# A change to a kernel

A Trainium2 kernel in Tile for eight cores. Each change is traced through the code before it is run; then its result is given, and at the end why.

## The inputs

From the reference program:

~~~python
kernel_name = 'mk_hybrid_d1_jaxref_r8_8713a9'
~~~

The reference program's inputs, by name, type and shape, before any split over the cores:

~~~text
L0_attn_a_x: bfloat16 [8, 256, 128]
L0_attn_a_Wq: bfloat16 [128, 128]
L0_attn_a_bq: bfloat16 [128]
L0_attn_a_Wk: bfloat16 [128, 128]
L0_attn_a_bk: bfloat16 [128]
L0_attn_a_Wv: bfloat16 [128, 128]
L0_attn_a_bv: bfloat16 [128]
L0_attn_a_Wo: bfloat16 [128, 128]
L0_attn_a_bo: bfloat16 [128]
L0_attn_b_W_K: bfloat16 [16, 64, 128]
L0_attn_b_W_Q: bfloat16 [16, 64, 128]
L0_attn_b_W_V: bfloat16 [16, 64, 128]
L0_attn_b_W_O: bfloat16 [128, 1024]
L0_ffn_centroids: bfloat16 [8, 128]
L0_ffn_ln_g: bfloat16 [8, 128]
L0_ffn_ln_b: bfloat16 [8, 128]
L0_ffn_w1: bfloat16 [8, 512, 128]
L0_ffn_b1: bfloat16 [8, 512]
L0_ffn_w2: bfloat16 [8, 128, 512]
L0_ffn_b2: bfloat16 [8, 128]
~~~

## The kernel

This version passes the check below.

~~~python
import contextlib
import math
import concourse.bass as bass
import concourse.tile as tile
from concourse import mybir
from concourse.masks import make_identity
BF = mybir.dt.bfloat16
F32 = mybir.dt.float32
U32 = mybir.dt.uint32
ALU = mybir.AluOpType
AF = mybir.ActivationFunctionType
AX = mybir.AxisListType
ET = mybir.EngineType
EPS = 1e-5
OFFS = [0, 1, 2, 4, 8, 16, 32, 64, 128]
CADD = 0.125
def input_shard_spec():
    return {"L0_attn_a_x": (("core_a", "core_b", "hbm"), None, None)}
def kernel(tc, ins, outs):
    nc = tc.nc
    I = {k.replace("L0_", ""): v[:] for k, v in ins.items()}
    with contextlib.ExitStack() as st:
        cp = st.enter_context(tc.sbuf_pool(name="cp", bufs=1))
        wp = st.enter_context(tc.sbuf_pool(name="wp", bufs=2))
        pp = st.enter_context(tc.psum_pool(name="pp", bufs=1))
        def big(name):
            return pp.tile([128, 512], F32, name=name, tag="big", bufs=5)
        def accp(name):
            return pp.tile([128, 512], F32, name=name, tag="acc", bufs=2)
        def tpp(name):
            return pp.tile([128, 512], F32, name=name, tag="tp", bufs=1)
        x0 = cp.tile([128, 2, 128], BF, name="x0")
        wa = cp.tile([128, 4, 128], BF, name="wa")
        rows = cp.tile([27, 128], BF, name="rows")
        b1r = cp.tile([128, 512], BF, name="b1r")
        wk = cp.tile([128, 4, 256], BF, name="wk")
        wq = cp.tile([128, 4, 256], BF, name="wq")
        won = cp.tile([128, 1024], BF, name="won")
        bo = cp.tile([1, 128], BF, name="bo")
        b2 = cp.tile([8, 128], BF, name="b2")
        idn = cp.tile([128, 128], BF, name="idn")
        nc.vector.memset(b1r[:], 0.0)
        nc.scalar.preload_act_table_set("natural_log_exp_and_others")
        nc.sync.dma_start(out=x0[:], in_=I["attn_a_x"][0].rearrange("(p c) d -> p c d", c=2))
        nc.scalar.dma_start(out=wa[:, 1, :], in_=I["attn_a_Wk"])
        nc.sync.dma_start(out=wa[:, 0, :], in_=I["attn_a_Wq"])
        nc.scalar.dma_start(out=wa[:, 2, :], in_=I["attn_a_Wv"])
        make_identity(nc, idn[:])
        for i, k in enumerate(["bq", "bk", "bv"]):
            nc.gpsimd.dma_start(out=rows[24 + i : 25 + i, :], in_=I["attn_a_" + k].unsqueeze(0))
        nc.gpsimd.dma_start(out=wq[:], in_=I["attn_b_W_Q"].rearrange("(j g) (p l) d -> (g p) j (l d)", g=4, l=2))
        nc.sync.dma_start(out=rows[0:8, :], in_=I["ffn_ln_g"])
        nc.sync.dma_start(out=rows[8:16, :], in_=I["ffn_ln_b"])
        nc.sync.dma_start(out=rows[16:24, :], in_=I["ffn_centroids"])
        nc.sync.dma_start(out=wk[:], in_=I["attn_b_W_K"].rearrange("(j g) (p l) d -> (g p) j (l d)", g=4, l=2))
        nc.sync.dma_start(out=wa[:, 3, :], in_=I["attn_a_Wo"])
        nc.sync.dma_start(out=b1r[0:8, :], in_=I["ffn_b1"])
        w1T = cp.tile([128, 8, 512], BF, name="w1T")
        for hf in range(2):
            nc.sync.dma_start_transpose(
                out=w1T[:, 4 * hf : 4 * hf + 4].rearrange("d e f -> d (e f)"),
                in_=I["ffn_w1"].rearrange("e f d -> (e f) d")[2048 * hf : 2048 * hf + 2048],
            )
        nc.sync.dma_start(out=bo[:], in_=I["attn_a_bo"].unsqueeze(0))
        nc.sync.dma_start(out=b2[:], in_=I["ffn_b2"])
        nc.sync.dma_start(out=won[:], in_=I["attn_b_W_O"])
        w2T = cp.tile([128, 4, 8, 128], BF, name="w2T")
        for c in range(4):
            nc.sync.dma_start_transpose(
                out=w2T[:, c].rearrange("f e d -> f (e d)"),
                in_=I["ffn_w2"].rearrange("e d f -> (e d) f")[:, c * 128 : (c + 1) * 128],
            )
        wvT = cp.tile([128, 1024], BF, name="wvT")
        nc.sync.dma_start_transpose(out=wvT[:], in_=I["attn_b_W_V"].rearrange("i h d -> (i h) d"))
        woT = cp.tile([128, 8, 128], BF, name="woT")
        idf = cp.tile([128, 128], F32, name="idf")
        sel = cp.tile([128, 8, 16, 8], BF, name="sel")
        bones = cp.tile([128, 16], BF, name="bones")
        ones1 = cp.tile([1, 128], BF, name="ones1")
        iota8 = cp.tile([128, 8], F32, name="iota8")
        kpad = cp.tile([128, 384], BF, name="kpad")
        vpad = cp.tile([128, 384], BF, name="vpad")
        vaug = cp.tile([128, 2, 16, 66], BF, name="vaug")
        wz = cp.tile([128, 512], BF, name="wz")
        cadd = cp.tile([128, 1], F32, name="cadd")
        eb = cp.tile([128, 8, 128], BF, name="eb")
        ex = cp.tile([128, 2, 10, 16], F32, name="ex")
        vec = cp.tile([128, 27], F32, name="vec")
        qv = cp.tile([128, 8], F32, name="qv")
        G = cp.tile([128, 8, 128], BF, name="G")
        waT = cp.tile([128, 4, 128], BF, name="waT")
        w1s = cp.tile([128, 8, 4, 128], BF, name="w1s")
        aT = cp.tile([128, 16, 128], BF, name="aT")
        gT = vec[:, 0:8]
        bT = vec[:, 8:16]
        centT = vec[:, 16:24]
        vqkv = vec[:, 24:27]
        def warm(n, pool=tpp, N=512):
            if n:
                pw = pool("pwarm")
                for _ in range(n):
                    nc.tensor.matmul(pw[:, 0:N], lhsT=wz[:, 0:128], rhs=wz[:, 0:N], start=True, stop=True)
        st.enter_context(tc.manual_schedule(engines={ET.PE, ET.Pool, ET.DVE, ET.Activation}))
        nc.vector.memset(wz[:], 0.0)
        nc.vector.memset(kpad[:, 0:128], 0.0)
        nc.vector.memset(vpad[:, 0:128], 0.0)
        nc.vector.memset(ones1[:], 1.0)
        nc.vector.memset(cadd[:], CADD)
        for e in range(8):
            nc.vector.memset(iota8[:, e : e + 1], float(e))
        nc.vector.tensor_copy(idf[:], idn[:])
        with nc.allow_low_precision("0/1 sums"):
            nc.vector.tensor_reduce(bones[:], idn[:].rearrange("p (h d) -> p h d", d=8), axis=AX.X, op=ALU.add)
        nc.gpsimd.memset(ex[:, :, 9, :], 256.0 - 9.0)
        nc.gpsimd.memset(vaug[:, :, :, 64:66], 1.0)
        nc.gpsimd.tensor_scalar(
            eb[:],
            idn[:, 0:8].unsqueeze(2).to_broadcast([128, 8, 128]),
            1.0 / (128 * CADD),
            1.0,
            op0=ALU.mult,
            op1=ALU.mult,
        )
        def stats(srcs, nm):
            s6 = wp.tile([128, 2, 6], F32, name="s6" + nm, tag="s6")
            mv = wp.tile([128, 2, 2], F32, name="mv" + nm, tag="mv")
            for c in range(2):
                nc.vector.bn_stats(s6[:, c, :], srcs[c])
            for c in range(2):
                nc.vector.bn_aggr(mv[:, c, :], s6[:, c, :])
            return mv
        def rsq(dst, src):
            nc.scalar.activation(dst, src, AF.Ln)
            nc.scalar.activation(dst, dst, AF.Exp, scale=-0.5)
        def norm(dst, srcs, mv, r):
            for c in range(2):
                nc.vector.tensor_scalar(
                    dst[:, c, :], srcs[c], mv[:, c, 0:1], r[:, c : c + 1], op0=ALU.subtract, op1=ALU.mult
                )
        def norm2(dst, srcs, mv, r):
            nb = wp.tile([128, 1], F32, name="nb", tag="nb")
            nc.vector.scalar_tensor_tensor(nb[:], mv[:, 1, 0:1], -1.0, r[:, 1:2], op0=ALU.mult, op1=ALU.mult)
            nc.vector.tensor_scalar(
                dst[:, 0, :], srcs[0], mv[:, 0, 0:1], r[:, 0:1], op0=ALU.subtract, op1=ALU.mult
            )
            nc.scalar.activation(dst[:, 1, :], srcs[1], AF.Identity, bias=nb[:], scale=r[:, 1:2])
        def to_feature(dst, src, nm):
            dv = dst[:].rearrange("d (p c) -> d c p", c=2)
            for c in range(2):
                p = big("pt" + nm)
                pb = p[:].bitcast(BF)
                nc.tensor.transpose(pb[:, 0:128], src[:, c, :], idn[:])
                if c == 0:
                    nc.vector.tensor_copy(dv[:, 0, :], pb[:, 0:128])
                else:
                    nc.scalar.activation(dv[:, 1, :], pb[:, 0:128], AF.Copy)
        def ln_norm(srcs, nm):
            mv = stats(srcs, nm)
            r = wp.tile([128, 2], F32, name="r" + nm, tag="r")
            nc.vector.tensor_scalar_add(r[:], mv[:, :, 1], EPS)
            rsq(r[:], r[:])
            xb = wp.tile([128, 2, 128], BF, name="xb" + nm, tag="xb")
            norm2(xb, srcs, mv, r)
            return xb
        def prep_A():
            pas = [big("pA") for _ in range(4)]
            for j in range(4):
                for l in range(2):
                    for g in range(4):
                        nc.tensor.matmul(
                            pas[g][:, j * 128 : (j + 1) * 128],
                            lhsT=wq[32 * g : 32 * g + 32, j, l * 128 : (l + 1) * 128],
                            rhs=wk[32 * g : 32 * g + 32, j, l * 128 : (l + 1) * 128],
                            start=(l == 0),
                            stop=(l == 1),
                            tile_position=(32 * g, 0),
                        )
            return pas
        def evac_A(pas, g):
            nc.scalar.activation(
                aT[:].rearrange("p (j g) b -> p g j b", g=4)[:, g], pas[g][:].rearrange("p (a b) -> p a b", a=4), AF.Copy
            )
        def prep_W(e):
            p = big("pW")
            nc.tensor.matmul(p[:], lhsT=G[:, e, :], rhs=w1T[:, e, :], start=True, stop=False)
            nc.tensor.matmul(p[:], lhsT=eb[:, e, :], rhs=b1r[:], start=False, stop=True)
            return p
        def evac_W(p, e, eng):
            d = w1s[:, e].rearrange("d c f -> d (c f)")
            if eng == "a":
                nc.scalar.activation(d, p[:], AF.Copy)
            else:
                nc.vector.tensor_copy(d, p[:])
        def prep_wo(g, eng):
            p = big("pwo")
            pb = p[:].bitcast(BF)
            for i in range(4):
                nc.tensor.transpose(
                    pb[:, i * 128 : (i + 1) * 128], won[:, (4 * g + i) * 128 : (4 * g + i + 1) * 128], idn[:]
                )
            d = woT[:, 4 * g : 4 * g + 4].rearrange("p a b -> p (a b)")
            if eng == "a":
                nc.scalar.activation(d, pb[:, 0:512], AF.Copy)
            else:
                nc.vector.tensor_copy(d, pb[:, 0:512])
        def attn_a():
            x = [x0[:, c, :] for c in range(2)]
            warm(7)
            pw = big("pw")
            pwb = pw[:].bitcast(BF)
            for i in (1, 0, 2):
                nc.tensor.transpose(pwb[:, i * 128 : (i + 1) * 128], wa[:, i, :], idn[:])
            xb = ln_norm(x, "a")
            xT = wp.tile([128, 256], BF, name="xTa", tag="xT")
            dv = xT[:].rearrange("d (p c) -> d c p", c=2)
            for c in range(2):
                p = big("pta")
                pb = p[:].bitcast(BF)
                nc.tensor.transpose(pb[:, 0:128], xb[:, c, :], idn[:])
                nc.vector.tensor_copy(dv[:, c, :], pb[:, 0:128])
            nc.scalar.activation(waT[:, 0:3].rearrange("p a b -> p (a b)"), pwb[:, 0:384], AF.Copy)
            pvc = big("pvec")
            pvb = pvc[:].bitcast(BF)
            nc.tensor.transpose(pvb[:, 0:27], rows[:], idn[0:27, 0:27])
            nc.vector.tensor_copy(vec[:], pvb[:, 0:27])
            pk = accp("pk")
            nc.tensor.matmul(pk[:, 0:256], lhsT=waT[:, 1, :], rhs=xT[:], start=True, stop=True)
            pq = accp("pq")
            nc.tensor.matmul(pq[:, 0:256], lhsT=waT[:, 0, :], rhs=xT[:], start=True, stop=True)
            pv = tpp("pv")
            nc.tensor.matmul(pv[:, 0:256], lhsT=waT[:, 2, :], rhs=xT[:], start=True, stop=True)
            nc.vector.tensor_scalar(qv[:], bT, 8.0 / 128, 0.0, op0=ALU.mult, op1=ALU.add)
            nc.vector.scalar_tensor_tensor(qv[:], gT, -1.0 / 128, qv[:], op0=ALU.mult, op1=ALU.add)
            q = wp.tile([128, 256], BF, name="q", tag="q")
            nc.scalar.activation(kpad[:, 128:384], pk[:, 0:256], AF.Identity, bias=vqkv[:, 1:2])
            nc.vector.tensor_scalar(q[:], pq[:, 0:256], vqkv[:, 0:1], 1.0 / math.sqrt(8.0), op0=ALU.add, op1=ALU.mult)
            vsum = wp.tile([128, 1], F32, name="vsum", tag="vsum")
            nc.scalar.activation(vpad[:, 128:384], pv[:, 0:256], AF.Identity, bias=vqkv[:, 2:3], accum_out=vsum[:])
            pas = prep_A()
            def mkG(e, eng):
                eng.tensor_scalar(G[:, e, :], idn[:], gT[:, e : e + 1], qv[:, e : e + 1], op0=ALU.mult, op1=ALU.add)
            mkG(0, nc.gpsimd)
            prod = wp.tile([128, 9, 256], BF, name="prod", tag="prod", bufs=1)
            order = [0, 2, 3, 4, 5, 6, 1, 7, 8]
            for i in order:
                o = OFFS[i]
                eng = nc.gpsimd if i in (7, 8) else nc.vector
                eng.tensor_mul(prod[:, i, :], q[:], kpad[:, 128 - o : 384 - o])
            for e in (1, 2, 3, 4):
                mkG(e, nc.gpsimd)
            nc.gpsimd.tensor_copy(
                sel[:], idn[:].rearrange("p (o h) -> p o h", o=8).unsqueeze(3).to_broadcast([128, 8, 16, 8])
            )
            for e in (5, 6, 7):
                mkG(e, nc.vector)
            for g in range(3):
                evac_A(pas, g)
            ps = tpp("ps")
            s4 = ps[:, 0:288].rearrange("p (c o h) -> p c o h", c=2, o=9)
            warm(2, accp, 256)
            for n, i in enumerate(order):
                if n:
                    warm(1, accp, 128)
                for c in range(2):
                    nc.tensor.matmul(
                        s4[:, c, i, :],
                        lhsT=prod[:, i, :].rearrange("d (p c) -> d c p", c=2)[:, c, :],
                        rhs=bones[:],
                        start=True,
                        stop=True,
                    )
            nc.scalar.activation(ex[:, :, 0:9, :], s4, AF.Exp)
            evac_A(pas, 3)
            pws = []
            for e in range(2):
                pws.append(prep_W(e))
            pw = tpp("pwo_a")
            nc.tensor.transpose(pw[:].bitcast(BF)[:, 0:128], wa[:, 3, :], idn[:])
            pws.append(prep_W(2))
            evac_W(pws[0], 0, "a")
            evac_W(pws[1], 1, "a")
            nc.scalar.activation(waT[:, 3, :], pw[:].bitcast(BF)[:, 0:128], AF.Copy)
            po = [accp("po0"), accp("po1")]
            for c in range(2):
                nc.tensor.matmul(po[c][:, 0:128], lhsT=idn[:], rhs=x0[:, c, :], start=True, stop=False)
                nc.tensor.matmul(po[c][:, 0:128], lhsT=ones1[:], rhs=bo[:], start=False, stop=False)
            z = wp.tile([128, 2, 16], F32, name="z", tag="z")
            nc.vector.tensor_reduce(z[:], ex[:].rearrange("p c o h -> p c h o"), axis=AX.X, op=ALU.add)
            nc.vector.reciprocal(z[:], z[:])
            w = wp.tile([128, 2, 10, 16], BF, name="w", tag="w")
            for c in range(2):
                nc.vector.scalar_tensor_tensor(
                    w[:, c, 0:9, :],
                    ex[:, c, 0:9, :],
                    -1.0,
                    z[:, c, :].unsqueeze(1).to_broadcast([128, 9, 16]),
                    op0=ALU.add,
                    op1=ALU.mult,
                )
            nc.scalar.activation(w[:, :, 9, :], z[:], AF.Copy)
            evac_W(pws[2], 2, "a")
            pts = [tpp("ptw0"), big("ptw1"), big("ptw2")]
            ptb = [p[:].bitcast(BF) for p in pts]
            for c in range(2):
                nc.tensor.transpose(ptb[c][:, 0:128], w[:, c, 0:8, :].rearrange("p o h -> p (o h)"), idn[:])
            for c in range(2):
                nc.tensor.transpose(
                    ptb[2][0:32, c * 128 : (c + 1) * 128],
                    w[:, c, 8:10, :].rearrange("p o h -> p (o h)"),
                    idn[:],
                )
            wT = wp.tile([128, 256], BF, name="wT", tag="wT")
            wT2 = wp.tile([32, 256], BF, name="wT2", tag="wT2")
            wTv = wT[:].rearrange("d (p c) -> d c p", c=2)
            nc.vector.tensor_copy(wTv[:, 0, :], ptb[0][:, 0:128])
            nc.scalar.activation(wTv[:, 1, :], ptb[1][:, 0:128], AF.Copy)
            nc.scalar.activation(
                wT2[:].rearrange("d (p c) -> d c p", c=2),
                ptb[2][0:32, 0:256].rearrange("d (c p) -> d c p", c=2),
                AF.Copy,
            )
            wv = wp.tile([128, 10, 256], BF, name="wv", tag="wv", bufs=1)
            for j in (2, 0, 3, 1, 4):
                pb = big("pb")
                pb9 = big("pb9") if j == 4 else None
                for h in range(2):
                    i = 2 * j + h
                    if i < 8:
                        nc.tensor.matmul(
                            pb[:, h * 256 : (h + 1) * 256],
                            lhsT=sel[:, i].rearrange("p h d -> p (h d)"),
                            rhs=wT[:],
                            start=True,
                            stop=True,
                        )
                    else:
                        nc.tensor.matmul(
                            (pb9 if h else pb)[:, 0:256],
                            lhsT=sel[0:32, i - 8].rearrange("p h d -> p (h d)"),
                            rhs=wT2[:],
                            start=True,
                            stop=True,
                        )
                if j in (1, 2, 3):
                    bcs = wp.tile([128, 512], BF, name="bcs", tag="bcs", bufs=3)
                    nc.scalar.activation(bcs[:], pb[:], AF.Copy)
                for h in range(2):
                    i = 2 * j + h
                    src = pb[:, h * 256 : (h + 1) * 256]
                    if i == 9:
                        nc.scalar.activation(wv[:, i, :], pb9[:, 0:256], AF.Copy, scale=vsum[:])
                        continue
                    o = OFFS[i]
                    if j in (1, 2, 3):
                        src = bcs[:, h * 256 : (h + 1) * 256]
                    eng = nc.gpsimd if i in (5, 7) else nc.vector
                    eng.tensor_mul(wv[:, i, :], src, vpad[:, 128 - o : 384 - o])
            pws.append(prep_W(3))
            for i in (4, 0, 1, 5, 6, 2, 3, 9, 7, 8):
                for c in range(2):
                    nc.tensor.matmul(
                        po[c][:, 0:128],
                        lhsT=wv[:, i, :].rearrange("d (p c) -> d c p", c=2)[:, c, :],
                        rhs=waT[:, 3, :],
                        start=False,
                        stop=(i == 8),
                    )
            for e in range(4, 8):
                pws.append(prep_W(e))
            evac_W(pws[3], 3, "a")
            evac_W(pws[4], 4, "a")
            x1 = cp.tile([128, 2, 128], F32, name="x1")
            return x1, [po[c][:, 0:128] for c in range(2)], pws
        def ffn(x, srcs, nm, odt, pws=None):
            s6 = wp.tile([128, 2, 6], F32, name="s6" + nm, tag="s6")
            mv = wp.tile([128, 2, 2], F32, name="mv" + nm, tag="mv")
            r4 = wp.tile([128, 2, 2], F32, name="r4" + nm, tag="r4")
            for c in range(2):
                nc.vector.bn_stats(s6[:, c, :], srcs[c])
            for c in range(2):
                nc.vector.bn_aggr(mv[:, c, :], s6[:, c, :])
                nc.vector.tensor_scalar(
                    r4[:, c, 0:1], mv[:, c, 1:2], 1.0 + EPS, EPS * EPS, op0=ALU.mult, op1=ALU.add
                )
                nc.vector.tensor_scalar_add(r4[:, c, 1:2], mv[:, c, 1:2], EPS)
                rsq(r4[:, c, :], r4[:, c, :])
            if pws is not None:
                evac_W(pws[5], 5, "a")
            else:
                warm(8)
            xb = wp.tile([128, 2, 128], BF, name="xb" + nm, tag="xb")
            xT = wp.tile([128, 2, 128], BF, name="xT" + nm, tag="xT")
            xh = wp.tile([128, 2, 128], F32, name="xh" + nm, tag="xh")
            acc = wp.tile([128, 2, 128], F32, name="acc" + nm, tag="acc")
            xhT = wp.tile([128, 256], F32, name="xhT" + nm, tag="xhT")
            xo = cp.tile([128, 2, 128], odt, name="xo" + nm)
            sl = wp.tile([128, 2, 8], F32, name="sl" + nm, tag="sl")
            slb = wp.tile([128, 2, 8], BF, name="slb" + nm, tag="slb")
            mx = wp.tile([128, 2, 8], F32, name="mx" + nm, tag="mx")
            al = wp.tile([128, 2], F32, name="al" + nm, tag="al")
            ix = wp.tile([128, 2, 8], U32, name="ix" + nm, tag="ix")
            ixf = wp.tile([128, 2], F32, name="ixf" + nm, tag="ixf")
            slT = wp.tile([8, 256], BF, name="slT" + nm, tag="slT")
            aff = wp.tile([128, 2, 8], F32, name="aff" + nm, tag="aff")
            hs = {}
            py = {}
            def nrm(dst, c, k):
                nc.vector.tensor_scalar(
                    dst[:, c, :], srcs[c], mv[:, c, 0:1], r4[:, c, k : k + 1], op0=ALU.subtract, op1=ALU.mult
                )
            def tr(c):
                p = big("pt" + nm)
                pb = p[:].bitcast(BF)
                nc.tensor.transpose(pb[:, 0:128], xb[:, c, :], idn[:])
                return pb[:, 0:128]
            def l1(hf, e, eng="a"):
                h = wp.tile([128, 4, 128], BF, name=f"h{hf}{e}" + nm, tag="h", bufs=4)
                ph = big("ph")
                for c in range(4):
                    nc.tensor.matmul(
                        ph[:, c * 128 : (c + 1) * 128], lhsT=w1s[:, e, c, :], rhs=xT[:, hf, :], start=True, stop=True
                    )
                hd = h[:].rearrange("p a b -> p (a b)")
                if eng == "d":
                    nc.vector.tensor_scalar_max(hd, ph[:], 0.0)
                else:
                    nc.scalar.activation(hd, ph[:], AF.Relu)
                hs[hf, e] = h
            def l2(hf, e):
                h = hs.pop((hf, e))
                if e % 4 == 0:
                    py[hf, e // 4] = accp("py")
                p = py[hf, e // 4]
                for c in range(4):
                    nc.tensor.matmul(
                        p[:, (e % 4) * 128 : (e % 4 + 1) * 128],
                        lhsT=h[:, c, :],
                        rhs=w2T[:, c, e, :],
                        start=(c == 0),
                        stop=(c == 3),
                    )
            def comb(hf, e, dst=None):
                p = py[hf, e // 4]
                nc.vector.scalar_tensor_tensor(
                    (acc if dst is None else dst)[:, hf, :],
                    p[:, (e % 4) * 128 : (e % 4 + 1) * 128],
                    sl[:, hf, e : e + 1],
                    acc[:, hf, :],
                    op0=ALU.mult,
                    op1=ALU.add,
                )
            def comb4(hf, g, dst=None):
                t4 = wp.tile([128, 4, 128], F32, name="t4" + nm, tag="t4")
                nc.vector.tensor_tensor(
                    t4[:],
                    py[hf, g][:].rearrange("p (a b) -> p a b", a=4),
                    sl[:, hf, 4 * g : 4 * g + 4].unsqueeze(2).to_broadcast([128, 4, 128]),
                    op=ALU.mult,
                )
                nc.gpsimd.tensor_add(t4[:, 0:2, :], t4[:, 0:2, :], t4[:, 2:4, :])
                nc.gpsimd.tensor_add(t4[:, 0, :], t4[:, 0, :], t4[:, 1, :])
                nc.gpsimd.tensor_add((acc if dst is None else dst)[:, hf, :], acc[:, hf, :], t4[:, 0, :])
            nrm(xb, 0, 0)
            nrm(xb, 1, 0)
            p0 = tr(0)
            nc.vector.tensor_scalar_add(xT[:, 0, :], p0, CADD)
            p1 = tr(1)
            nc.scalar.activation(xT[:, 1, :], p1, AF.Identity, bias=cadd[:])
            l1(0, 0)
            nrm(xh, 0, 1)
            nrm(xh, 1, 1)
            ptx = tpp("ptx" + nm)
            l1(0, 1, "d")
            for c in range(2):
                nc.tensor.transpose(ptx[:, c * 128 : (c + 1) * 128], xh[:, c, :], idf[:])
            nc.scalar.activation(xhT[:], ptx[:, 0:256], AF.Copy)
            l1(0, 2)
            pa = tpp("pa" + nm)
            for c in range(2):
                nc.tensor.matmul(
                    pa[:, c * 8 : (c + 1) * 8],
                    lhsT=xhT[:, c * 128 : (c + 1) * 128],
                    rhs=centT,
                    start=True,
                    stop=True,
                )
            for c in range(2):
                nc.scalar.activation(x[:, c, :], srcs[c], AF.Copy)
            nc.gpsimd.tensor_add(acc[:], x[:], xh[:])
            nc.vector.tensor_copy(aff[:].rearrange("p c e -> p (c e)"), pa[:, 0:16])
            for c in range(2):
                nc.vector.max(mx[:, c, :], aff[:, c, :])
            for c in range(2):
                nc.vector.max_index(ix[:, c, :], mx[:, c, :], aff[:, c, :])
            nc.vector.tensor_copy(ixf[:], ix[:, :, 0])
            l1(0, 3)
            l2(0, 0)
            nc.scalar.activation(al[:], mx[:, :, 0], AF.Exp, scale=-1.0)
            l1(0, 4)
            l2(0, 1)
            nc.vector.tensor_scalar_add(al[:], al[:], 1.0)
            nc.vector.reciprocal(al[:], al[:])
            for c in range(2):
                nc.vector.tensor_scalar(
                    sl[:, c, :], iota8[:], ixf[:, c : c + 1], al[:, c : c + 1], op0=ALU.is_equal, op1=ALU.mult
                )
            nc.vector.tensor_copy(slb[:], sl[:])
            l1(0, 5)
            l2(0, 2)
            if pws is not None:
                evac_W(pws[6], 6, "d")
                evac_W(pws[7], 7, "d")
            l1(0, 6)
            l2(0, 3)
            comb4(0, 0)
            pst = tpp("pst" + nm)
            pstb = pst[:].bitcast(BF)
            for c in range(2):
                nc.tensor.transpose(pstb[0:8, c * 128 : (c + 1) * 128], slb[:, c, :], idn[:])
            nc.vector.tensor_copy(slT[:], pstb[0:8, 0:256])
            l1(0, 7)
            l2(0, 4)
            l1(1, 0)
            l2(0, 5)
            pb2 = tpp("pb2" + nm)
            for c in range(2):
                nc.tensor.matmul(
                    pb2[:, c * 128 : (c + 1) * 128],
                    lhsT=slT[:, c * 128 : (c + 1) * 128],
                    rhs=b2[:],
                    start=True,
                    stop=True,
                )
            nc.vector.tensor_tensor(
                acc[:].rearrange("p c d -> p (c d)"), acc[:].rearrange("p c d -> p (c d)"), pb2[:, 0:256], op=ALU.add
            )
            l1(1, 1)
            l2(0, 6)
            l1(1, 2)
            l2(0, 7)
            comb4(0, 1, xo)
            l1(1, 3)
            l2(1, 0)
            comb(1, 0)
            l1(1, 4)
            l2(1, 1)
            comb(1, 1)
            l1(1, 5)
            l2(1, 2)
            comb(1, 2)
            l1(1, 6)
            l2(1, 3)
            comb(1, 3)
            l1(1, 7)
            l2(1, 4)
            comb(1, 4)
            l2(1, 5)
            comb(1, 5)
            l2(1, 6)
            comb(1, 6)
            l2(1, 7)
            comb(1, 7, xo)
            return xo
        def attn_b(x):
            xb = ln_norm([x[:, c, :] for c in range(2)], "b")
            xT = wp.tile([128, 256], BF, name="xTb", tag="xT")
            prep_wo(0, "a")
            prep_wo(1, "a")
            warm(4)
            to_feature(xT, xb, "b")
            y = wp.tile([128, 16, 256], BF, name="y", tag="y", bufs=1)
            e0 = wp.tile([128, 16, 256], BF, name="e0", tag="e0", bufs=1)
            e1 = wp.tile([128, 16, 128], BF, name="e1", tag="e1", bufs=1)
            zn = wp.tile([128, 2, 16, 64], BF, name="zn", tag="zn", bufs=1)
            zT = wp.tile([128, 8, 256], BF, name="zT", tag="zT", bufs=1)
            def yv(g):
                py = big("pY")
                for i in range(2):
                    nc.tensor.matmul(
                        py[:, i * 256 : (i + 1) * 256], lhsT=aT[:, 2 * g + i, :], rhs=xT[:], start=True, stop=True
                    )
                yd = y[:, 2 * g : 2 * g + 2, :].rearrange("p a b -> p (a b)")
                if g in (0, 2, 3, 5, 7):
                    nc.vector.tensor_copy(yd, py[:])
                else:
                    nc.scalar.activation(yd, py[:], AF.Copy)
            def causal(t, n):
                nc.gpsimd.affine_select(
                    out=t,
                    in_=t,
                    compare_op=ALU.is_ge,
                    fill=0.0,
                    base=0,
                    pattern=[[0, n], [1, 128]],
                    channel_multiplier=-1,
                )
            def sv0(g, i):
                ps = big("pS")
                h = 4 * g + 2 * i
                nc.tensor.matmul(
                    ps[:], lhsT=xT[:, 0:128], rhs=y[:, h : h + 2, :].rearrange("p a b -> p (a b)"), start=True, stop=True
                )
                nc.scalar.activation(e0[:, h : h + 2, :].rearrange("p a b -> p (a b)"), ps[:], AF.Exp, scale=0.125)
                causal(e0[:, h : h + 2, 0:128], 2)
            def sv1(g):
                ps = big("pS")
                h = 4 * g
                nc.tensor.matmul(
                    ps[:].rearrange("p (a b) -> p a b", a=4),
                    lhsT=xT[:, 128:256],
                    rhs=y[:, h : h + 4, 128:256],
                    start=True,
                    stop=True,
                )
                nc.scalar.activation(e1[:, h : h + 4, :].rearrange("p a b -> p (a b)"), ps[:], AF.Exp, scale=0.125)
                causal(e1[:, h : h + 4, :], 4)
            def sv(g):
                if g < 3:
                    sv0(g, 0)
                    sv0(g, 1)
                    sv1(g)
                else:
                    sv1(g)
                    sv0(g, 0)
                    sv0(g, 1)
            def av(g):
                pzs = []
                for c in range(2):
                    pz = accp("pz")
                    z4 = pz[:, 0:260].rearrange("p (h f) -> p h f", h=4)
                    for i in range(4):
                        h = 4 * g + i
                        nc.tensor.matmul(
                            z4[:, i, :],
                            lhsT=e0[:, h, c * 128 : (c + 1) * 128],
                            rhs=vaug[:, 0, h, 0:65],
                            start=True,
                            stop=(c == 0),
                        )
                        if c == 1:
                            nc.tensor.matmul(
                                z4[:, i, :], lhsT=e1[:, h, :], rhs=vaug[:, 1, h, 0:65], start=False, stop=True
                            )
                    pzs.append(z4)
                rzs = []
                for c in range(2):
                    rz = wp.tile([128, 4], F32, name="rz", tag="rz", bufs=4)
                    nc.vector.reciprocal(rz[:], pzs[c][:, :, 64])
                    rzs.append(rz)
                for c in range(2):
                    nc.vector.tensor_tensor(
                        zn[:, c, 4 * g : 4 * g + 4, :],
                        pzs[c][:, :, 0:64],
                        rzs[c][:].unsqueeze(2).to_broadcast([128, 4, 64]),
                        op=ALU.mult,
                    )
            def tz(g):
                pt = tpp("pzt")
                ptb = pt[:].bitcast(BF)
                for i in range(2):
                    for c in range(2):
                        nc.tensor.transpose(
                            ptb[:, (2 * i + c) * 128 : (2 * i + c + 1) * 128],
                            zn[:, c, 4 * g + 2 * i : 4 * g + 2 * i + 2, :].rearrange("p h f -> p (h f)"),
                            idn[:],
                        )
                nc.scalar.activation(
                    zT[:, 2 * g : 2 * g + 2, :].rearrange("p a b -> p (a b)"), ptb[:, 0:512], AF.Copy
                )
            def tz_last(g):
                pts = [big("pzt").bitcast(BF) if False else big("pzt")[:].bitcast(BF) for _ in range(2)]
                for c in range(2):
                    for i in range(2):
                        nc.tensor.transpose(
                            pts[i][:, c * 128 : (c + 1) * 128],
                            zn[:, c, 4 * g + 2 * i : 4 * g + 2 * i + 2, :].rearrange("p h f -> p (h f)"),
                            idn[:],
                        )
                nc.scalar.activation(zT[:, 2 * g, :], pts[0][:, 0:256], AF.Copy)
                nc.vector.tensor_copy(zT[:, 2 * g + 1, :], pts[1][:, 0:256])
            def vproj(j, hf):
                pv = big("pV")
                nc.tensor.matmul(
                    pv[:],
                    lhsT=xT[:, j * 128 : (j + 1) * 128],
                    rhs=wvT[:, hf * 512 : (hf + 1) * 512],
                    start=True,
                    stop=True,
                )
                nc.vector.tensor_copy(
                    vaug[:, j, 8 * hf : 8 * hf + 8, 0:64], pv[:].rearrange("p (h f) -> p h f", h=8)
                )
            yv(0)
            yv(1)
            yv(2)
            sv0(0, 0)
            sv0(0, 1)
            yv(3)
            sv1(0)
            vproj(0, 0)
            yv(4)
            sv0(1, 0)
            vproj(1, 0)
            sv0(1, 1)
            sv1(1)
            yv(5)
            yv(6)
            av(0)
            sv0(2, 0)
            sv0(2, 1)
            yv(7)
            tz(0)
            vproj(0, 1)
            sv1(2)
            vproj(1, 1)
            av(1)
            sv1(3)
            sv0(3, 0)
            sv0(3, 1)
            tz(1)
            av(2)
            tz(2)
            po = [big("poB0"), big("poB1")]
            def oproj(js):
                for c in range(2):
                    for j in js:
                        nc.tensor.matmul(
                            po[c][:, 0:128],
                            lhsT=zT[:, j, :].rearrange("d (p c) -> d c p", c=2)[:, c, :],
                            rhs=woT[:, j, :],
                            start=False,
                            stop=(j == 7),
                        )
            for c in range(2):
                nc.tensor.matmul(po[c][:, 0:128], lhsT=idf[:], rhs=x[:, c, :], start=True, stop=False)
            oproj(range(4))
            av(3)
            oproj(range(4, 6))
            warm(2)
            tz_last(3)
            oproj(range(6, 8))
            x3 = cp.tile([128, 2, 128], F32, name="x3")
            return x3, [po[c][:, 0:128] for c in range(2)]
        x1, src1, pws = attn_a()
        x2 = ffn(x1, src1, "f", F32, pws)
        x3, src3 = attn_b(x2)
        x4 = ffn(x3, src3, "g", BF)
        every = cp.tile([128, 8, 256], BF, name="every")
        with tc.collective(replica_groups=[list(range(8))], shared_outs=[every[:]], sems=1) as cc:
            (recv,) = cc.sems
            cc.remote_dma_broadcast_einops(
                every[:], x4[:].rearrange("p c d -> p (c d)"), remote_sem=recv, repeat="R p f -> S p R f"
            )
            cc.wait_inc(recv, 16, acquire=[every[:]])
        nc.sync.dma_start(out=outs[0][:].rearrange("r (p c) d -> p r (c d)", c=2), in_=every[:])
~~~

## The check

Each version is built for the chip and then run in the instruction-level simulator with its race detector on. The run must end, and the outputs must be finite and agree with the reference within bounds. A version can fail by a data race, a semaphore race, a deadlock, NaN or inf, wrong values, a read of memory that it has not written, or a refusal by the build. The simulator fills memory that was never written with NaN and refuses most reads of bytes that still belong to an earlier tile. Tile gives a tile its slot at its first write; tiles of one tag take their slots in the order in which the code first writes them, while other ready work may be reordered; a deadlock over slots is found when the kernel is built.

## Change 1, to the kernel above

~~~diff
--- before.py
+++ after.py
@@ -371,7 +371,7 @@
             evac_W(pws[4], 4, "a")
             x1 = cp.tile([128, 2, 128], F32, name="x1")
             return x1, [po[c][:, 0:128] for c in range(2)], pws
-        def ffn(x, srcs, nm, odt, pws=None):
+        def ffn(x, srcs, nm, odt, pws=None, hook=None):
             s6 = wp.tile([128, 2, 6], F32, name="s6" + nm, tag="s6")
             mv = wp.tile([128, 2, 2], F32, name="mv" + nm, tag="mv")
             r4 = wp.tile([128, 2, 2], F32, name="r4" + nm, tag="r4")
@@ -384,10 +384,12 @@
                 )
                 nc.vector.tensor_scalar_add(r4[:, c, 1:2], mv[:, c, 1:2], EPS)
                 rsq(r4[:, c, :], r4[:, c, :])
+            for c in range(2):
+                nc.scalar.activation(x[:, c, :], srcs[c], AF.Copy)
             if pws is not None:
                 evac_W(pws[5], 5, "a")
             else:
-                warm(8)
+                warm(7)
             xb = wp.tile([128, 2, 128], BF, name="xb" + nm, tag="xb")
             xT = wp.tile([128, 2, 128], BF, name="xT" + nm, tag="xT")
             xh = wp.tile([128, 2, 128], F32, name="xh" + nm, tag="xh")
@@ -404,9 +406,10 @@
             aff = wp.tile([128, 2, 8], F32, name="aff" + nm, tag="aff")
             hs = {}
             py = {}
-            def nrm(dst, c, k):
+            def nrm(dst, c, k, s=None):
                 nc.vector.tensor_scalar(
-                    dst[:, c, :], srcs[c], mv[:, c, 0:1], r4[:, c, k : k + 1], op0=ALU.subtract, op1=ALU.mult
+                    dst[:, c, :],
+                    s or x[:, c, :], mv[:, c, 0:1], r4[:, c, k : k + 1], op0=ALU.subtract, op1=ALU.mult
                 )
             def tr(c):
                 p = big("pt" + nm)
@@ -439,16 +442,6 @@
                         start=(c == 0),
                         stop=(c == 3),
                     )
-            def comb(hf, e, dst=None):
-                p = py[hf, e // 4]
-                nc.vector.scalar_tensor_tensor(
-                    (acc if dst is None else dst)[:, hf, :],
-                    p[:, (e % 4) * 128 : (e % 4 + 1) * 128],
-                    sl[:, hf, e : e + 1],
-                    acc[:, hf, :],
-                    op0=ALU.mult,
-                    op1=ALU.add,
-                )
             def comb4(hf, g, dst=None):
                 t4 = wp.tile([128, 4, 128], F32, name="t4" + nm, tag="t4")
                 nc.vector.tensor_tensor(
@@ -460,20 +453,23 @@
                 nc.gpsimd.tensor_add(t4[:, 0:2, :], t4[:, 0:2, :], t4[:, 2:4, :])
                 nc.gpsimd.tensor_add(t4[:, 0, :], t4[:, 0, :], t4[:, 1, :])
                 nc.gpsimd.tensor_add((acc if dst is None else dst)[:, hf, :], acc[:, hf, :], t4[:, 0, :])
-            nrm(xb, 0, 0)
-            nrm(xb, 1, 0)
+            nrm(xb, 0, 0, srcs[0])
             p0 = tr(0)
             nc.vector.tensor_scalar_add(xT[:, 0, :], p0, CADD)
-            p1 = tr(1)
-            nc.scalar.activation(xT[:, 1, :], p1, AF.Identity, bias=cadd[:])
             l1(0, 0)
             nrm(xh, 0, 1)
             nrm(xh, 1, 1)
             ptx = tpp("ptx" + nm)
-            l1(0, 1, "d")
             for c in range(2):
                 nc.tensor.transpose(ptx[:, c * 128 : (c + 1) * 128], xh[:, c, :], idf[:])
-            nc.scalar.activation(xhT[:], ptx[:, 0:256], AF.Copy)
+            if pws is None:
+                l1(0, 1, "d")
+                nc.scalar.activation(xhT[:], ptx[:, 0:256], AF.Copy)
+            else:
+                evac_W(pws[6], 6, "d")
+                evac_W(pws[7], 7, "d")
+                nc.scalar.activation(xhT[:], ptx[:, 0:256], AF.Copy)
+                l1(0, 1)
             l1(0, 2)
             pa = tpp("pa" + nm)
             for c in range(2):
@@ -484,15 +480,13 @@
                     start=True,
                     stop=True,
                 )
-            for c in range(2):
-                nc.scalar.activation(x[:, c, :], srcs[c], AF.Copy)
-            nc.gpsimd.tensor_add(acc[:], x[:], xh[:])
             nc.vector.tensor_copy(aff[:].rearrange("p c e -> p (c e)"), pa[:, 0:16])
             for c in range(2):
                 nc.vector.max(mx[:, c, :], aff[:, c, :])
             for c in range(2):
                 nc.vector.max_index(ix[:, c, :], mx[:, c, :], aff[:, c, :])
             nc.vector.tensor_copy(ixf[:], ix[:, :, 0])
+            nrm(xb, 1, 0)
             l1(0, 3)
             l2(0, 0)
             nc.scalar.activation(al[:], mx[:, :, 0], AF.Exp, scale=-1.0)
@@ -507,9 +501,9 @@
             nc.vector.tensor_copy(slb[:], sl[:])
             l1(0, 5)
             l2(0, 2)
-            if pws is not None:
-                evac_W(pws[6], 6, "d")
-                evac_W(pws[7], 7, "d")
+            p1 = tr(1)
+            nc.vector.tensor_scalar_add(xT[:, 1, :], p1, CADD)
+            nc.gpsimd.tensor_add(acc[:], x[:], xh[:])
             l1(0, 6)
             l2(0, 3)
             comb4(0, 0)
@@ -541,31 +535,37 @@
             comb4(0, 1, xo)
             l1(1, 3)
             l2(1, 0)
-            comb(1, 0)
             l1(1, 4)
             l2(1, 1)
-            comb(1, 1)
             l1(1, 5)
             l2(1, 2)
-            comb(1, 2)
+            if hook:
+                hook(0)
             l1(1, 6)
             l2(1, 3)
-            comb(1, 3)
+            comb4(1, 0)
             l1(1, 7)
-            l2(1, 4)
-            comb(1, 4)
-            l2(1, 5)
-            comb(1, 5)
-            l2(1, 6)
-            comb(1, 6)
-            l2(1, 7)
-            comb(1, 7, xo)
+            if hook:
+                hook(1)
+            for e in range(4, 8):
+                h = hs.pop((1, e))
+                p = accp("py") if e == 4 else big("py")
+                for c in range(4):
+                    nc.tensor.matmul(p[:, 0:128], lhsT=h[:, c, :], rhs=w2T[:, c, e, :], start=(c == 0), stop=(c == 3))
+                nc.vector.scalar_tensor_tensor(
+                    (xo if e == 7 else acc)[:, 1, :],
+                    p[:, 0:128],
+                    sl[:, 1, e : e + 1],
+                    acc[:, 1, :],
+                    op0=ALU.mult,
+                    op1=ALU.add,
+                )
             return xo
         def attn_b(x):
+            prep_wo(0, "a")
+            prep_wo(1, "a")
             xb = ln_norm([x[:, c, :] for c in range(2)], "b")
             xT = wp.tile([128, 256], BF, name="xTb", tag="xT")
-            prep_wo(0, "a")
-            prep_wo(1, "a")
             warm(4)
             to_feature(xT, xb, "b")
             y = wp.tile([128, 16, 256], BF, name="y", tag="y", bufs=1)
@@ -580,7 +580,7 @@
                         py[:, i * 256 : (i + 1) * 256], lhsT=aT[:, 2 * g + i, :], rhs=xT[:], start=True, stop=True
                     )
                 yd = y[:, 2 * g : 2 * g + 2, :].rearrange("p a b -> p (a b)")
-                if g in (0, 2, 3, 5, 7):
+                if g in (1, 2, 3, 5, 7):
                     nc.vector.tensor_copy(yd, py[:])
                 else:
                     nc.scalar.activation(yd, py[:], AF.Copy)
@@ -623,10 +623,10 @@
                     sv1(g)
                     sv0(g, 0)
                     sv0(g, 1)
-            def av(g):
+            def av(g, pool=accp):
                 pzs = []
                 for c in range(2):
-                    pz = accp("pz")
+                    pz = pool("pz")
                     z4 = pz[:, 0:260].rearrange("p (h f) -> p h f", h=4)
                     for i in range(4):
                         h = 4 * g + i
@@ -719,7 +719,6 @@
             sv0(3, 1)
             tz(1)
             av(2)
-            tz(2)
             po = [big("poB0"), big("poB1")]
             def oproj(js):
                 for c in range(2):
@@ -734,9 +733,10 @@
             for c in range(2):
                 nc.tensor.matmul(po[c][:, 0:128], lhsT=idf[:], rhs=x[:, c, :], start=True, stop=False)
             oproj(range(4))
-            av(3)
+            av(3, big)
+            tz(2)
             oproj(range(4, 6))
-            warm(2)
+            warm(1)
             tz_last(3)
             oproj(range(6, 8))
             x3 = cp.tile([128, 2, 128], F32, name="x3")
~~~

### Trace

**Step 1: the diff, hunk by hunk.**
- `ffn` gains `hook=None`.
- The ACT copies `srcs` → `x` move up to directly after `rsq`; `warm(8)` becomes `warm(7)` (tag tp).
- `nrm` gains `s` and reads `s or x[:, c, :]`.
- `comb` is deleted.
- Only half 0 of `xb`/`xT` is made at first. With `pws`, the evacuations of `pws[6]`, `pws[7]` move before the `xhT` copy, and `l1(0, 1)` goes after it on ACT.
- The old x copies and the `acc` add leave their place; `nrm(xb, 1, 0)` follows `ixf`.
- `tr(1)`, a DVE add into `xT[:, 1, :]` and the `acc` add come after `l2(0, 2)`.
- The tail of half 1 uses `comb4(1, 0)`, then four tiles for e = 4..7 (one acc, three big), each combined on DVE.
- `prep_wo` moves before `ln_norm`.
- The engines of `yv(0)` and `yv(1)` swap.
- `av` takes a pool; `tz(2)` moves after `av(3, big)`; `warm(2)` becomes `warm(1)`.

**Step 2: the early x copy and `nrm`.** Who writes `x[:, c, :]` before `nrm(xh, 0, 1)` reads it? `nc.scalar.activation(x[:, c, :], srcs[c], AF.Copy)` now stands ahead of it for both c, and the tile is F32, so the value is unchanged. `nrm(xb, 0, 0, srcs[0])` reads PSUM as its only tensor input; `mv` and `r4` are per-partition scalars. `s or ...` takes the truth value of an access pattern. The printed lines do not define that operation, and an ordinary object is true. Were it false, `x` would supply the same numbers. Only a truth test that raises would fail, and nothing printed suggests one.

**Step 3: reads of `srcs` by two engines.** DVE (`bn_stats`, `nrm`) and ACT (copy) read the same bank. The Trainium skill's PSUM page says that two engines reading one bank × quadrant together collide, so an ordering is needed. These are traced accesses to one tile, and Tile serializes same-bank pairs of different engines. Both orders follow program order on each queue, so no cycle forms: the copy depends on `bn_stats`, and `nrm` on the copy.

**Step 4: slots at the start of the first `ffn`.** The five big slots hold pW3..pW7. `evac_W` of 3 and 4 is on ACT in `attn_a`, and of 5 in `ffn` before any Relu. `tr(0)` takes the slot of pW3, `ph` of (0,0) that of pW4, and (0,1) that of pW5 or of the transpose. Evacuations 6 and 7 wait only on finished matmuls, and DVE reaches them after `nrm(xh, 1, 1)`. ACT then has Relu(0,0), the `xhT` copy, Relu(0,1). The copy waits for PE transposes of `xh`, which stand before `l1(0, 1)` on PE. No loop exists. `w1s[:, 6]` and `w1s[:, 7]` are written well before `l1(0, 6)` and `l1(0, 7)`.

**Step 5: acc slots in the first `ffn`.** po0 and po1 fill both acc slots. `l2(0, 0)` needs one. Their last readers are now the x copies and `nrm(xb, 0, 0, srcs[0])`, all earlier than anything that depends on `l2(0, 0)`. This release is earlier than before.

**Step 6: second half of `xT`.** Could `l1(1, 0)` read `xT[:, 1, :]` unwritten? The chain is `nrm(xb, 1, 0)` on DVE, `p1 = tr(1)` on PE after `l2(0, 2)`, `nc.vector.tensor_scalar_add(xT[:, 1, :], p1, CADD)`, and only later `l1(1, 0)`. For a deadlock DVE would have to wait at p1 for PE while PE waits for DVE work after it. PE before `tr(1)` needs Relu(0,5), which follows `al`'s Exp on ACT, which needs `mx`; DVE writes `mx` earlier. Slots for (0,3)..(0,5) come free through ACT Relus. The wait is satisfiable.

**Step 7: `acc`.** `nc.gpsimd.tensor_add(acc[:], x[:], xh[:])` now precedes `comb4(0, 0)`, the first accumulation into it. The `pb2` add on DVE covers both halves after that. `comb4(0, 1, xo)` reads the sum. For half 1, `comb4(1, 0)` adds experts 0..3 on Pool, and then e = 4 reads `acc[:, 1, :]` on DVE, a tracked read after write. e = 7 writes `xo[:, 1, :]`. Each of the eight experts is added once, with `sl[:, 1, ...]`.

**Step 8: the tail's tiles.** The h tag has four slots. `l1(1, 7)` runs with h(1,4), (1,5), (1,6) alive and takes the slot that `l2(1, 3)` released. The pops are (1,4)..(1,7), all present. In the acc tag, py(1,0) takes the slot of py(0,0), read by `comb4(0, 0)`; the e = 4 tile takes that of py(0,1), read by `comb4(0, 1, xo)`. The three big tiles follow the `ph` tiles, whose Relus are issued earlier. Each group has four matmuls into columns 0:128 with start on c = 0, in its own bank, so clearing bits harms no other group. The third t4 waits for Pool to finish the first. No call to `comb` remains, and `hook` stays None, so both branches are skipped.

**Step 9: the second `ffn`.** `srcs` are poB0 and poB1 in big. The later reads of them are the copies and one `nrm`, before `tr(0)` is needed. Three other big slots hold `av`/`tz_last` tiles with readers already issued. `l1(0, 1, "d")` puts a Relu on DVE after `nrm(xh, 1, 1)`; its matmuls follow the ptx transposes, which need only `xh`.

**Step 10: start of `attn_b`.** `prep_wo` needs two big slots after the tiles for e = 5..7: three plus two is five, and the earlier `ph` tiles are read by ACT before these evacuations. `to_feature` then reuses slots released by DVE combinations that precede `bn_stats` or by the ACT evacuations that precede `rsq`. `woT` still has all eight columns before `oproj`. In `yv`, the list swaps group 0 to ACT and group 1 to DVE; each group is written once, before `sv0(0, 0)` or `sv0(0, 1)` reads it.

**Step 11: `av(3, big)` beside live poB tiles.** Live: poB0, poB1, pz0, pz1, leaving one slot. `tz_last` needs two. Its first tile takes the fifth slot, whose last score tile was read by an Exp before `av(3)` could run. Its second needs pz0 released by DVE's `zn` multiply for c = 0. That multiply needs only `av(3)` matmuls, already ahead on PE. The transposes need that `zn` anyway. So PE waits on DVE, and DVE does not wait on PE beyond it. The accumulations in poB0 and poB1 keep whole banks, so a `start=True` in a pz bank does not reach them.

**Step 12: `tz(2)` moved.** `oproj(range(4))` uses zT 0..3, made by `tz(0)` and `tz(1)`. `oproj(range(4, 6))` uses zT 4 and 5, and `tz(2)` stands before it. The single tp slot goes pzt → pwarm → pwarm of `ffn` → ptx; ACT's copy of pzt depends only on transposes ahead of the warm matmul.

**Step 13: weighing.** No fault was found. The riskiest new access is `av(3, big)` with four of five big slots live, closed by the `zn` multiply, which releases pz0 without needing later PE work. The untested truth value in `s or x[:, c, :]` is the remaining doubt. Arithmetic is the same apart from summation order. The forecast is that it passes.

Verdict before the run: it passes the check (chance of passing: 87 in 100).

### Result

The version passed the check.

## Why change 1 passed

A near version deadlocked:

~~~text
concourse.bass_interp.DeadlockException: Deadlock detected!
Tile py_525 (needed by I-526, InstMatmult from kernel.py::435) is waiting for a slot of tag 'acc' of pool 'pp' (bufs=2); all of that tag's slots are held by po0_348, po1_349.
If the tiles on a line above must be live at the same time, raise bufs= for their tag or give some of them another tag.
Core 0, ins I-527, InstMatmult from kernel.py::435 deadlocked waiting for instruction I-526, InstMatmult from kernel.py::435 to start in instruction I-527
Core 0, ins I-528, InstMatmult from kernel.py::435 deadlocked waiting for instruction I-527, InstMatmult from kernel.py::435 to start in instruction I-528
[cut]
~~~

From that version to this one:

~~~diff
--- before.py
+++ after.py
@@ -385,4 +385,6 @@
                 nc.vector.tensor_scalar_add(r4[:, c, 1:2], mv[:, c, 1:2], EPS)
                 rsq(r4[:, c, :], r4[:, c, :])
+            for c in range(2):
+                nc.scalar.activation(x[:, c, :], srcs[c], AF.Copy)
             if pws is not None:
                 evac_W(pws[5], 5, "a")
@@ -405,7 +407,8 @@
             hs = {}
             py = {}
-            def nrm(dst, c, k):
+            def nrm(dst, c, k, s=None):
                 nc.vector.tensor_scalar(
-                    dst[:, c, :], srcs[c], mv[:, c, 0:1], r4[:, c, k : k + 1], op0=ALU.subtract, op1=ALU.mult
+                    dst[:, c, :],
+                    s or x[:, c, :], mv[:, c, 0:1], r4[:, c, k : k + 1], op0=ALU.subtract, op1=ALU.mult
                 )
             def tr(c):
@@ -451,5 +454,5 @@
                 nc.gpsimd.tensor_add(t4[:, 0, :], t4[:, 0, :], t4[:, 1, :])
                 nc.gpsimd.tensor_add((acc if dst is None else dst)[:, hf, :], acc[:, hf, :], t4[:, 0, :])
-            nrm(xb, 0, 0)
+            nrm(xb, 0, 0, srcs[0])
             p0 = tr(0)
             nc.vector.tensor_scalar_add(xT[:, 0, :], p0, CADD)
@@ -501,6 +504,4 @@
             p1 = tr(1)
             nc.vector.tensor_scalar_add(xT[:, 1, :], p1, CADD)
-            for c in range(2):
-                nc.scalar.activation(x[:, c, :], srcs[c], AF.Copy)
             nc.gpsimd.tensor_add(acc[:], x[:], xh[:])
             l1(0, 6)
~~~

The easiest place to break is the first `accp("py")`, in `l2(0, 0)`. Tag `acc` has `bufs=2`, and both slots hold po0 and po1, which are `srcs` in the first `ffn`. The rule, from the code and the message: py gets a slot only after every reader of po0 or of po1 has run. This version places `nc.scalar.activation(x[:, c, :], srcs[c], AF.Copy)` right after `rsq`. `nrm(xh, ...)` and `nrm(xb, 1, 0)` then read `x`. The last readers of `srcs`, those copies and `nrm(xb, 0, 0, srcs[0])`, all stand before `l2(0, 0)` and need no PE work behind it.

The near version had the copies after `p1 = tr(1)`, behind Relu(0,4) and Relu(0,5) on ACT. Those Relus need `l1(0, 4)` and `l1(0, 5)`, which stand behind `l2(0, 0)` on PE. PE waits for the slot, ACT for PE, and the slot for ACT. The message shows it: py_525, needed by I-526, waits while po0_348 and po1_349 hold the tag, and I-527 waits behind I-526. Line 435 of the near version is the matmul in `l2`. Tiles of one tag are first written in code order, and the first acc tile after po0 and po1 is that of `l2(0, 0)`, so with po0 and po1 still the holders it is that tile.

On a chip. No chip run of this version is shown, and a pass in the simulator leaves that open.

The trace in hindsight. The forecast was right. Step 5 decided it: "all earlier than anything that depends on `l2(0, 0)`" names the two slots and their last readers, the ground on which the near version deadlocked.

Step 6 is false in "PE before `tr(1)` needs Relu(0,5)". Before it PE needs Relu(0,2), for `l2(0, 2)`; p1 is the eighth big tile counted from `tr(0)`, so of the tiles from there on only three have to be released, such as p0, ph(0,0) and ph(0,1). Exp of `al` is issued after Relu(0,3) and is not needed either. "Slots for (0,3)..(0,5) come free through ACT Relus" is incomplete: DVE also releases big slots, with its read of p0, its evacuations of `pws[6]` and `pws[7]`, and in the second `ffn` its Relu(0,1), all queued ahead of its read of p1. The conclusion stands.

Step 13 ranks `av(3, big)` as riskiest, while the near version's run puts the break at `acc`.

Step 2 rested on a guess about the truth value in `s or x[:, c, :]`; the pass settles that it does not raise.

To carry over. When reads of a PSUM tile are moved later in a manually scheduled kernel, list the tile's last reader on each engine and check that none is queued behind work that needs the PE instruction waiting for that tile's slot.
